# A change to a kernel

A Trainium2 kernel in raw Bass for eight cores. Each change is traced through the code before it is run; then its result is given, and at the end why.

## The inputs

The reference program's inputs, by name, type and shape, before any split over the cores:

~~~text
x: float32 [4, 512, 512]
ctx_2048: float32 [4, 512, 512]
L0_attn_Wq: float32 [512, 512]
L0_attn_bq: float32 [512]
L0_attn_Wk: float32 [512, 512]
L0_attn_bk: float32 [512]
L0_attn_Wv: float32 [512, 512]
L0_attn_bv: float32 [512]
L0_attn_Wo: float32 [512, 512]
L0_attn_bo: float32 [512]
L0_ffn_gate_w: float32 [2816, 512]
L0_ffn_down_w: float32 [512, 1408]
L0_ffn_gate_norm_w: float32 [512]
L0_ffn_down_norm_w: float32 [1408]
L1_attn_W_qkv: float32 [512, 6144]
L1_attn_conv_w: float32 [6144, 1, 4]
L1_attn_W_z: float32 [512, 2048]
L1_attn_W_b: float32 [512, 16]
L1_attn_W_a: float32 [512, 16]
L1_attn_dt_bias: float32 [16]
L1_attn_A_log: float32 [16]
L1_attn_norm_weight: float32 [128]
L1_attn_W_out: float32 [2048, 512]
L1_xattn_Wh: float32 [4, 128, 128]
L1_xattn_wg_w: float32 [512, 512]
L1_xattn_wo_w: float32 [512, 512]
L1_xattn_gn_gamma: float32 [512]
L1_xattn_gn_beta: float32 [512]
L1_ffn_Wc: float32 [1024, 512]
L1_ffn_temperature: float32 []
L1_ffn_genes: float32 [1024, 64]
L1_ffn_Wd: float32 [512, 64]
L1_ffn_Wu: float32 [512, 64]
L1_ffn_norm_w: float32 [512]
L1_ffn_scale: float32 []
~~~

## The kernel

This version passes the check below. Parts that the changes do not touch are left out, as marked.

~~~python
from contextlib import ExitStack
import numpy as np
import concourse.bass as bass
from concourse import mybir
F32 = mybir.dt.float32
BF16 = mybir.dt.bfloat16
ALU = mybir.AluOpType
ACT = mybir.ActivationFunctionType
AX = mybir.AxisListType
P = 128
CORES = 8
B, SEQ, D = 4, 512, 512
OWN = SEQ // CORES
# ... lines 14 to 16 left out
TILES = B * TPB
ROUND = 1.5 * 2.0 ** 23
FIRST_LEVEL = 5
(C_IDENT, C_AFTER, C_UPTO, C_NOTYET, C_HEADS, C_ONES) = range(6)
# ... lines 21 to 23 left out
class Steps:
    def __init__(self, sem, names):
        self.sem, self.names, self.last = sem, list(names), -1
        assert len(set(self.names)) == len(self.names)
    def start(self):
        return self.sem, len(self.names)
    def step(self, name):
        self.last = (self.last + 1) % len(self.names)
        assert self.names[self.last] == name, (self.names[self.last], name)
        return self.sem, 1
    def now(self, i, name):
        return self.sem, max(i * len(self.names) + len(self.names) + self.names.index(name) + 1, 1)
    def before(self, i, name):
        return self.now(i - 1, name)
def each(name, n):
    return [f"{name}{i}" for i in range(n)]
def wide(ap, n):
    return ap.unsqueeze(2).to_broadcast([ap.shape[0], ap.shape[1], n])
def linear_attention(nc, A, x_tok, squares, columns, psum):
    FIRST_BANK = 6
    with ExitStack() as ctx:
        def sb(name, shape, dt=F32):
            return ctx.enter_context(nc.sbuf_tensor("la_" + name, shape, dt))
# ... lines 47 to 50 left out
        x_t = [sb(f"x_t{d}", [P, KT, SEQ]) for d in range(2)]
        q_t, q_relu = sb("q_t", [P, KT, SEQ]), sb("q_relu", [P, KT, SEQ])
        k_lin, k_tok, v_tok = sb("k_lin", [P, TPB, D]), sb("k_tok", [P, TPB, D]), sb("v_tok", [P, TPB, KT, P + 1])
# ... lines 54 to 58 left out
        def sem(name):
            return ctx.enter_context(nc.semaphore("la_" + name))
        rows_in, x_t_in = sem("rows_in"), [sem(f"x_t_in{d}") for d in range(2)]
# ... lines 62 to 75 left out
        def _(sp):
# ... lines 77 to 89 left out
        def _(pe):
# ... lines 91 to 156 left out
        def _(act):
# ... lines 158 to 194 left out
        def _(pool):
# ... lines 196 to 211 left out
        def _(dve):
# ... lines 213 to 255 left out
def fetch_ternary(engine, A, raw, raw_in):
    for n in range(raw.shape[1]):
        src = A["gate_t"][n * P:(n + 1) * P, :] if n < KT else A["down_pieces"][n - KT]
        engine.dma_start(raw[:, n, :], src).then_inc(raw_in[n], 16)
def cross_attention(nc, A, x_tok, squares, columns, psum, raw, raw_in, w_tern, w_mean, inv_rms):
    G = P // 64
    with ExitStack() as ctx:
        def sb(name, shape, dt=F32):
            return ctx.enter_context(nc.sbuf_tensor("xa_" + name, shape, dt))
# ... lines 265 to 270 left out
        ident = squares[:, C_IDENT, :]
        groups = [(j, g) for j in range(KT) for g in range(G)]
        def sem(name):
            return ctx.enter_context(nc.semaphore("xa_" + name))
# ... lines 275 to 278 left out
        pe_turn = Steps(sem("pe_turn"), [f"turn{j}{g}" for j, g in groups])
# ... lines 280 to 287 left out
        _, N, WIDTH = w_tern.shape
# ... lines 289 to 298 left out
        def has(t):
            return 0 <= t < TILES
# ... lines 301 to 303 left out
        def _(sp):
# ... lines 305 to 312 left out
        def _(pool):
# ... lines 314 to 320 left out
            def add(t):
                pool.wait_ge(*scaled_did.now(t, "did"))
                pool.wait_ge(*mixed_did.now(t, "did"))
                pool.tensor_tensor(x_tok[:, t, :], x_tok[:, t, :], mixed[:, :], ALU.add).then_inc(*res_did.step("did"))
# ... lines 325 to 331 left out
        def _(pe):
            for e in (scored, pe_turn, pe_mix, pe_tern):
                pe.sem_inc(*e.start())
            def scores(t, j):
# ... lines 336 to 403 left out
        def _(act):
# ... lines 405 to 477 left out
        def _(dve):
# ... lines 479 to 501 left out
                dve.tensor_tensor(mixed[:, :], mix_bank[:, :], spread[:, :], ALU.mult).then_inc(*mixed_did.step("did"))
# ... lines 503 to 577 left out
def ternary_ffn(nc, A, x_tok, squares, columns, psum, w_tern, w_mean, inv_rms):
    INTER = A["down_t"].shape[0]
    IT = INTER // P
    CHUNK = INTER // 4
    S = 2
    with ExitStack() as ctx:
        def sb(name, shape, dt=F32):
            return ctx.enter_context(nc.sbuf_tensor("tf_" + name, shape, dt))
        gate_norm, down_norm = sb("gate_norm", [P, D]), sb("down_norm", [P, INTER])
        ident, live = sb("ident", [P, P], BF16), sb("live", [P, TILES])
        xn, xq = [sb(f"xn{s}", [P, D]) for s in range(S)], [sb(f"xq{s}", [P, D], BF16) for s in range(S)]
        xq_t = [sb(f"xq_t{s}", [P, KT, P], BF16) for s in range(S)]
        tanh = [sb(f"tanh{k}", [P, CHUNK]) for k in range(2)]
# ... lines 591 to 604 left out
        def sem(name):
            return ctx.enter_context(nc.semaphore("tf_" + name))
        norms_in, ident_ready, std_did, rstd_did, shift_did = (sem(n) for n in ("norms_in", "ident_ready", "std_did", "rstd_did", "shift_did"))
        PAIRS = TILES // S
# ... lines 609 to 617 left out
        dve_input, dve_gate, dve_output = (Steps(sem(n), names) for n, names in (
# ... lines 619 to 625 left out
        def has(i):
            return 0 <= i < PAIRS
        @block.sync
        def _(sp):
# ... lines 630 to 633 left out
        def _(pool):
# ... lines 635 to 662 left out
        def _(pe):
# ... lines 664 to 724 left out
        def _(act):
# ... lines 726 to 812 left out
        def _(dve):
# ... lines 814 to 863 left out
            def sums(i, s):
# ... lines 865 to 908 left out
            for t in range(DVE_TILES):
                dve.tensor_scalar(x_tok[:, t, :], x_tok[:, t, :], all_moments[:, t, 0:1], rstd[:, t:t + 1],
                                  ALU.subtract, ALU.mult)
def delta_attention(nc, A, x_tok, x_own, squares, columns, psum, later):
    H, C, S, TAPS, HP = 16, TPB, 2, 4, P // 2
    PAIRS = H * B // S
    Q, K, V, Z = range(4)
    HALO = OWN + TAPS - 1
    Z0 = 2 ** FIRST_LEVEL
    NB = P // Z0
# ... lines 919 to 924 stand in the diff
        x_t = outer.enter_context(nc.sbuf_tensor("da_x_t", [P, KT, B, SEQ], F32))
        sum_q = outer.enter_context(nc.sbuf_tensor("da_sum_q", [P, OWN_TILES, H], F32))
# ... lines 927 to 931 left out
        w_out = x_t[:, :, :, :].rearrange("p c b n -> p (c b) n")
        with ExitStack() as ctx:
            def sb(name, shape, dt=F32):
                return ctx.enter_context(nc.sbuf_tensor("da_" + name, shape, dt))
            def sem(name):
                return ctx.enter_context(nc.semaphore("da_" + name))
            def two(name, shape, dt=F32):
                return [sb(f"{name}{s}", shape, dt) for s in range(S)]
            ident = squares[:, C_IDENT, :]
            dt_bias, neg_a = sb("dt_bias", [P, H]), sb("neg_a", [P, H])
            taps = sb("taps", [P, H, 3 * TAPS])
# ... lines 943 to 949 stand in the diff
            v_feat, half_tanh = two("v_feat", [P, SEQ]), two("half_tanh", [P, SEQ])
            sums, eps_sums, inv_sums = (sb(n, [P, S, C]) for n in ("sums", "eps_sums", "inv_sums"))
# ... lines 952 to 962 stand in the diff
            outer_product = sb("outer_product", [BLOCKS, Z0 * Z0 // 4])
            p_t = [sb(f"p_t{d}", [P, S, OWN]) for d in range(2)]
            rest, delta, state, rhs = (two(n, [P, P]) for n in ("rest", "delta", "state", "rhs"))
            o_state = sb("o_state", [P, P])
            conv_q, square_q = sb("conv_q", [P, B, OWN]), sb("square_q", [P, B, OWN])
            q_own = [sb(f"q_own{d}", [P, B, OWN]) for d in range(HEADS)]
            z_gate = [sb(f"z_gate{d}", [P, OWN_TILES, P]) for d in range(HEADS)]
            project_bank, turn_bank = psum[0:2], psum[2]
            invert_bank, scan_bank, side_bank = psum[3:5], psum[5:7], psum[7]
            first, second = ([bank[:, n * P:(n + 1) * P] for bank in scan_bank] for n in range(2))
            within, recalled, scores = (side_bank[:, n * P:(n + 1) * P] for n in range(3))
# ... lines 974 to 988 stand in the diff
            pe_out = Steps(sem("pe_out"), ["out"])
            pe_query = Steps(sem("pe_query"), ["q", "z", "norms"])
            act_project = staged("act", "project", ["tap_k", "tanh_k", "tap_v", "tanh_v"])
            act_turn = staged("act", "turn", ["k_tok", "sums", "v_tok"])
            act_root = Steps(sem("act_root"), ["root"])
            act_invert = staged("act", "invert", ["yt5", "yt6"])
            act_side = Steps(sem("act_side"), each("decay", S))
            act_scan = staged("act", "scan", ["rest0", "rest1", "rest2", "delta"])
            act_query = Steps(sem("act_query"), ["tap", "tanh", "square", "tanh_z"])
# ... lines 998 to 1002 left out
            dve_invert = staged("dve", "invert", ["t5", "u5", "u_left", "u_right", "u_decay"])
            dve_scores = Steps(sem("dve_scores"), ["p_t"])
# ... lines 1005 to 1011 stand in the diff
            blocks_in_did, inverses_out = sem("blocks_in_did"), sem("inverses_out")
            grams_out, u_in = ([sem(f"{n}{d}") for d in range(2)] for n in ("grams_out", "u_in"))
            block = ctx.enter_context(nc.Block())
            def blocks(ap):
                return ap.rearrange("p (c n) -> p c n", n=P)
# ... lines 1017 to 1019 left out
            def has(i):
                return 0 <= i < PAIRS
            def at(i, s):
                return i // 2, i % 2 * 2 + s
            def chunks_of(i, s, ap):
                h, b = at(i, s)
                return ap[:, b * C:(b + 1) * C, h]
            def chunk_of(i, s, c, ap):
                h, b = at(i, s)
                return ap[:, b * C + c, h:h + 1]
            def own_rows(s):
                return slice(s * OWN, (s + 1) * OWN)
            def keys(i, s, c):
# ... lines 1033 to 1038 stand in the diff
                return scales[:, i % SCALES, s, which, c:c + 1]
            @block.sync
            def _(sp):
                sp.dma_start(w_ba, A["w_ba"].rearrange("(c p) n -> p c n", p=P)).then_inc(once_in, 16)
                sp.dma_start(dt_bias[:, :], A["dt_bias"].partition_broadcast(P)).then_inc(once_in, 16)
                sp.dma_start(neg_a[:, :], A["a_log"].partition_broadcast(P)).then_inc(once_in, 16)
                sp.dma_start(taps[:, :, :], A["conv"].rearrange("p (h k) -> p h k", h=H)).then_inc(once_in, 16)
                sp.dma_start(norm_col[:, :], A["norm_col"]).then_inc(once_in, 16)
                for b in range(B):
                    sp.dma_start(x_own[own_rows(b % S), b // S, :], x_tok[P - OWN:P, b * C + C - 1, :]).then_inc(own_in, 16)
                def weights_of(h):
                    if h >= 2:
                        sp.wait_ge(*pe_project[1].now(2 * (h - 2) + 1, "v"))
# ... lines 1052 to 1057 stand in the diff
                def grams_of(i):
                    for s in range(S):
                        sp.wait_ge(*dve_turn[s].now(i, "n_t"))
# ... lines 1061 to 1078 left out
                def inverse_of(i):
                    for s in range(S):
                        sp.wait_ge(*pe_scan[s].now(i - 2, "w3"))
# ... lines 1082 to 1086 left out
                    weights_of(h)
                sp.wait_ge(*act_pre.now(0, "decay"))
# ... lines 1089 to 1100 stand in the diff
                        blocks_of(it // 2)
                    if it % 2 == 1 and has(it - 2):
                        inverse_of(it - 2)
                sp.wait_ge(*pe_project[1].now(PAIRS - 1, "v"))
                sp.wait_ge(*pe_query.now(H - 1, "z"))
# ... lines 1106 to 1112 stand in the diff
                    if n >= 8:
                        pe.wait_ge(*(dve_pre if n % 2 else act_pre).now(0, f"x_t{n - 8}"))
                    for j in range(C):
                        mm = pe.transpose(psum[n % 8][:, j * P:(j + 1) * P], x_tok[:, b * C + j, c * P:(c + 1) * P], ident)
                    mm.then_inc(*pe_pre.step(f"x_t{n}"))
                pe.wait_ge(*act_pre.now(0, f"x_t{TILES - 2}"))
                pe.wait_ge(*dve_pre.now(0, f"x_t{TILES - 1}"))
                def gates_and_decays():
# ... lines 1121 to 1126 left out
                    pe.wait_ge(*act_pre.now(0, "ba_rows"))
                    for c in range(C):
                        mm = pe.transpose(psum[7][:, c * P:(c + 1) * P], ba_rows[:, c * P:(c + 1) * P], ident)
                    mm.then_inc(*pe_pre.step("turn_ba"))
                def decay_sums():
                    pe.wait_ge(*dve_pre.now(0, "g_log"))
                    for out, which in ((psum[4][:, 0:TILES * H], C_UPTO), (psum[4][:, TILES * H:2 * TILES * H], C_AFTER),
                                       (psum[5][:, 0:TILES * H], C_ONES)):
# ... lines 1135 to 1141 stand in the diff
                        if c == 0 and n == 0:
                            pe.wait_ge(w_in[h % 2], 16 * (h // 2 + 1))
                            pe.wait_ge(*dve_project[s].now(i - 1, "tap_v3"))
                            if s == 0:
                                pe.wait_ge(*(dve_query.now(i // 2, "tap3") if i % 2 else dve_query.now(i // 2 - 1, "z_gate")))
                        elif c == 0:
                            pe.wait_ge(*dve_project[s].now(i, "tap_k3"))
                        mm = pe.matmul(project_bank[s][:, :], weights[h % 2][:, c, K + n, :], x_t[:, c, b, :],
# ... lines 1150 to 1163 left out
                def turn_v(i, s):
                    pe.wait_ge(*dve_project[s].now(i, "silu_v"))
                    pe.wait_ge(*(act_turn[0].now(i, "v_tok") if s else dve_turn[1].now(i, "n_t")))
                    for c in range(C):
                        mm = pe.transpose(turn_bank[:, c * P:(c + 1) * P], v_feat[s][:, c * P:(c + 1) * P], ident)
                    mm.then_inc(*pe_turn[s].step("v"))
                def norms(h):
                    pe.wait_ge(*act_query.now(h, "square"))
                    for t in range(OWN_TILES):
# ... lines 1173 to 1191 stand in the diff
                        pe.wait_ge(*dve_turned.now(i, "t"))
                        pe.wait_ge(*dve_invert[s].now(i - 1, "u_decay"))
                    else:
                        pe.wait_ge(*dve_invert[s].now(i, "u5"))
                    for left, right in pairs_of(l):
                        for c in range(C):
                            mm = pe.matmul(out[right, c * z:(c + 1) * z], n_t(i, s)[left, c, right], t_[left, s, c, 0:z],
                                           start=True, stop=True)
                    mm.then_inc(*pe_invert[s].step(f"yt{l}"))
                def off_both(i, s, l):
# ... lines 1202 to 1204 left out
                    if l == 5:
                        _, right = pairs_of(l)[0]
                        for c in range(C):
                            pe.matmul(out[right, (C + c) * z:(C + c + 1) * z], u[right, c, right], y[s][right, c, :],
                                      start=True, stop=True)
                    for left, right in pairs_of(l):
                        for c in range(C):
                            mm = pe.matmul(out[left, C * HP + c * z:C * HP + (c + 1) * z], y[s][right, c, :],
# ... lines 1213 to 1219 stand in the diff
                        mm = pe.matmul(scores[:, own_rows(s)], keys(i, s, C - 1), q_own[h % HEADS][:, b, :], start=True, stop=True)
                    mm.then_inc(*pe_scores.step("qk"))
                def weigh(i, s, c):
                    if c:
                        pe.wait_ge(*dve_scan[s].now(i, f"rhs{c}"))
                    else:
                        pe.wait_ge(*dve_invert[s].now(i, "u_decay"))
                        pe.wait_ge(*act_turn[s].now(i, "v_tok"))
                        pe.wait_ge(*act_scan[s].now(i - 1, "delta"))
                    pe.matmul(second[s], inverse(i, s)[:, c, :], rhs[s][:, :] if c else v_tok[i % VALUES][:, s, 0, :],
                              start=True, stop=True).then_inc(*pe_scan[s].step(f"w{c}"))
                def grow(i, s, c):
                    pe.wait_ge(*act_scan[s].now(i, f"rest{c}"))
                    pe.matmul(first[s], k_tok[i % TOKENS][:, s, c, :], rest[s][:, :], start=True, stop=True) \
                        .then_inc(*pe_scan[s].step(f"grow{c}"))
                def recall(i, s, c):
                    pe.wait_ge(*dve_scan[s].now(i, f"state{c - 1}"))
# ... lines 1237 to 1245 stand in the diff
                        pe.matmul(within[own_rows(s), :], p_t[i % 2][:, s, :], delta[s][:, :], start=True, stop=True)
                        mm = pe.matmul(recalled[own_rows(s), :], q_own[h % HEADS][:, b, :], state[s][:, :], start=True, stop=True)
                    mm.then_inc(*pe_out.step("out"))
                def own_queries(h):
                    pe.wait_ge(*dve_project[0].now(2 * h, "tap_v3"))
                    for c in range(KT):
                        mm = pe.matmul(query_bank[:, 0:B * HALO].rearrange("p (b n) -> p b n", b=B), weights[h % 2][:, c, Q, :],
                                       x_t[:, c, :, SEQ - HALO:SEQ], start=c == 0, stop=c == KT - 1)
# ... lines 1254 to 1263 left out
                for it in range(PAIRS + SOLVED + 1):
# ... lines 1265 to 1272 left out
                    if it == SOLVED:
                        pe.wait_ge(own_in, 32 * B)
                    products(0, 0, 0, 1)
                    scan(r, weigh, 0)
                    products(0, 0, 2, 3)
# ... lines 1278 to 1292 stand in the diff
                    products(0, 1, 0, 1)
                    scan(r, recall, 2)
# ... lines 1295 to 1299 left out
                    scan(r, grow, 2)
                    scan(n, off_both, 5)
# ... lines 1302 to 1309 stand in the diff
                        gram(a, 1)
                    scan(n, off_left, 6)
                    if has(a):
                        if a % 2 == 0:
                            own_queries(a // 2)
                        else:
# ... lines 1316 to 1321 stand in the diff
                        norms(a // 2)
                    if has(n):
                        queries(n)
                    if has(a):
                        turn_v(a, 0)
            @block.scalar
# ... lines 1328 to 1335 stand in the diff
                def gates_and_decays():
                    act.wait_ge(once_in, 80)
                    act.activation(neg_a[:, :], neg_a[:, :], ACT.Exp).then_inc(*act_pre.step("neg_a"))
                    act.wait_ge(*pe_pre.now(0, "ba"))
                    act.activation(ba_rows, psum[6][:, :], ACT.Copy).then_inc(*act_pre.step("ba_rows"))
                    act.wait_ge(*pe_pre.now(0, "turn_ba"))
                    act.activation(gains[:, 0, :, :].rearrange("p (b c) h -> p b c h", b=B),
                                   psum[7][:, :].rearrange("p (c b n) -> p b c n", c=C, b=B)[:, :, :, 0:H],
                                   ACT.Tanh, scale=0.5).then_inc(*act_pre.step("tanh"))
                    act.wait_ge(*dve_pre.now(0, "g_in"))
                    act.activation(g_abs[:, :, :], g_in[:, :, :], ACT.Abs).then_inc(*act_pre.step("abs"))
                    act.wait_ge(*act_pre.now(0, "abs"))
                    act.activation(g_exp[:, :, :], g_abs[:, :, :], ACT.Exp, scale=-1.0).then_inc(*act_pre.step("exp"))
                    act.wait_ge(*act_pre.now(0, "exp"))
                    act.activation(g_abs[:, :, :], g_exp[:, :, :], ACT.Ln, bias=columns[:, V_ONE:V_ONE + 1]) \
# ... lines 1351 to 1360 stand in the diff
                    if n == 0:
                        act.wait_ge(*pe_scan[s].now(i - KEYS, "state_k3"))
                    else:
                        act.wait_ge(*pe_turn[s].now(i - 1, "v"))
                    act.activation(v_feat[s][:, :] if n else k_feat[i % KEYS][:, s, :], project_bank[s][:, :], ACT.Copy,
                                   scale=taps[:, h, (K + n) * TAPS + 3:(K + n) * TAPS + 4]).then_inc(*act_project[s].step(f"tap_{name}"))
                def tanh(i, s, n, name):
# ... lines 1368 to 1390 left out
                def turned_v(i, s):
                    act.wait_ge(*pe_turn[s].now(i, "v"))
                    act.wait_ge(*dve_scan[s].now(i - VALUES, "rhs3"))
                    act.wait_ge(*act_root.now(i, "root"))
                    for c in range(C):
                        did = act.activation(v_tok[i % VALUES][:, s, c, :], turn_bank[:, c * P:(c + 1) * P], ACT.Copy,
# ... lines 1397 to 1405 stand in the diff
                    for left, right in pairs_of(l):
                        did = act.activation(y[right, :, :], invert_bank[s][right, 0:C * z].rearrange("p (c n) -> p c n", n=z),
                                             ACT.Copy, scale=-1.0)
                    did.then_inc(*act_invert[s].step(f"yt{l}"))
                def weighted(i, s, c):
                    act.wait_ge(*pe_scan[s].now(i, f"w{c}"))
# ... lines 1412 to 1503 left out
                squared_output(PAIRS - 1)
            @block.gpsimd
            def _(pool):
                for e in (pool_pre, pool_solve, pool_output, pool_decay):
                    pool.sem_inc(*e.start())
                for d in range(2):
                    pool.memset(u_both[d][:, :, :, :], 0.0).then_inc(*pool_pre.step(f"zero{d}"))
# ... lines 1511 to 1520 stand in the diff
                    pool.memset(blocks_inv[:, :, :], 0.0).then_inc(*pool_solve.step("clear"))
                    pool.wait_ge(*pool_solve.now(h, "clear"))
# ... lines 1523 to 1552 left out
            def _(dve):
# ... lines 1554 to 1560 left out
                    dve.tensor_scalar(neg_a[:, :], neg_a[:, :], -1.0, None, ALU.mult).then_inc(*dve_pre.step("neg_a"))
# ... lines 1562 to 1583 left out
                def conv_taps(i, s, n, name):
                    h, _ = at(i, s)
# ... lines 1586 to 1600 left out
                    dve.tensor_copy(sum_q[:, :, h], norm_sums).then_inc(*dve_query.step("norms"))
# ... lines 1602 to 1629 left out
                def new(s, rows, at, z):
                    return invert_bank[s][rows, at:at + C * z].rearrange("p (c n) -> p c n", n=z)
                def double5(i, s):
                    z = Z0
                    dve.wait_ge(*pe_invert[s].now(i, "uu5"))
                    left, right = pairs_of(5)[0]
                    dve.tensor_copy(t_[right, s, :, left], new(s, right, C * z, z)).then_inc(*dve_invert[s].step("t5"))
                    for left, right in pairs_of(5):
                        did = dve.tensor_copy(inverse(i, s)[left, :, right], new(s, left, C * HP, z))
                    did.then_inc(*dve_invert[s].step("u5"))
                def decayed_left(i, s):
# ... lines 1641 to 1654 stand in the diff
                    dve.wait_ge(*pe_out.now(i - 2, "out"))
# ... lines 1656 to 1662 stand in the diff
                        dve.wait_ge(*(act_query.now(h, "tap") if k == 1 else dve_query.now(h, f"tap{k - 1}")))
                        dve.scalar_tensor_tensor(conv_q[:, :, :], query_bank[:, 0:B * HALO].rearrange("p (b n) -> p b n", b=B)
                                                 [:, :, 3 - k:HALO - k], taps[:, h, Q * TAPS + 3 - k:Q * TAPS + 4 - k],
                                                 conv_q[:, :, :], ALU.mult, ALU.add).then_inc(*dve_query.step(f"tap{k}"))
                def silu_q(h):
                    dve.wait_ge(*act_query.now(h, "tanh"))
# ... lines 1669 to 1740 left out
def delta_outputs(nc, A, x_own, gated, sum_o, sum_q, norm_col, w_out, w_out_in, squares, columns, psum, held):
    H, T = gated.shape[2], OWN_TILES
    with ExitStack() as ctx:
        def sb(name, shape, dt=F32):
            return ctx.enter_context(nc.sbuf_tensor("do_" + name, shape, dt))
        def sem(name):
            return ctx.enter_context(nc.semaphore("do_" + name))
# ... lines 1748 to 1758 left out
        def _(sp):
            held.fetch(sp, A)
        @block.tensor
        def _(pe):
# ... lines 1763 to 1777 left out
        def _(act):
# ... lines 1779 to 1794 left out
        def _(dve):
# ... lines 1796 to 1825 left out
class RetentionTables:
    def __init__(self, nc, ctx, A):
        def sb(name, shape):
            return ctx.enter_context(nc.sbuf_tensor("rt_" + name, shape, F32, side="right"))
# ... lines 1830 to 1835 left out
        def sem(name):
            return ctx.enter_context(nc.semaphore("rt_" + name))
# ... lines 1838 to 1840 left out
        for dst, src in ((self.w_h, A["wh"]), (self.w_h_t, A["wh_t"])):
# ... lines 1842 to 1849 left out
        for dst, src in ((self.w_gate, A["wg"]), (self.w_o, A["wo2"])):
            engine.dma_start(dst[:, :, :], src.rearrange("(c p) n -> p c n", p=P)).then_inc(self.rest_in, 16)
        for dst, src in ((self.gamma, A["gn_gamma"]), (self.beta, A["gn_beta"])):
            engine.dma_start(dst[:, :], src.partition_broadcast(P)).then_inc(self.rest_in, 16)
def retention(nc, A, x_own, squares, columns, psum, held, tables, inv_rms):
    H, T, S = D // P, OWN_TILES, B // OWN_TILES
    w_h, w_h_t, mask, ctx_t, ctx_tok = held.w_h, held.w_h_t, held.mask, held.ctx_t, held.ctx_tok
    w_gate, w_o, gamma, beta = held.w_gate, held.w_o, held.gamma, held.beta
    with ExitStack() as ctx:
        def sb(name, shape, dt=F32):
            return ctx.enter_context(nc.sbuf_tensor("rt_" + name, shape, dt))
        def sem(name):
            return ctx.enter_context(nc.semaphore("rt_" + name))
        x_t, q_t, q_back = sb("x_t", [P, KT, T * P]), sb("q_t", [P, H, T * P]), sb("q_back", [P, H, T * P])
# ... lines 1864 to 1867 left out
        ident = squares[:, C_IDENT, :]
        pe_x, act_x, dve_x = Steps(sem("pe_x"), each("turn", T)), Steps(sem("act_x"), ["turn0"]), Steps(sem("dve_x"), ["turn1"])
        pe_q, act_q, dve_q = Steps(sem("pe_q"), ["q0", "q1", "back0", "back1"]), Steps(sem("act_q"), ["q0", "back0"]), Steps(sem("dve_q"), ["q1", "back1"])
        pe_score, pe_mix, pe_out = (Steps(sem(n), ["did"]) for n in ("pe_score", "pe_mix", "pe_out"))
# ... lines 1872 to 1880 left out
        def _(sp):
            tables.fetch(sp, A)
        @block.tensor
        def _(pe):
# ... lines 1885 to 1903 left out
            def scores(h):
# ... lines 1905 to 1959 left out
        def _(act):
# ... lines 1961 to 1995 left out
        def _(dve):
# ... lines 1997 to 2044 left out
class GeneTables:
    def __init__(self, nc, ctx, A):
        def sb(name, shape):
            return ctx.enter_context(nc.sbuf_tensor("gt_" + name, shape, F32))
# ... lines 2049 to 2062 left out
def gene_ffn(nc, A, x_own, squares, columns, psum, tables, inv_rms):
    GENES, GD = A["genes"].shape
    ROUNDS, S = 4, OWN_TILES
    MARK = -3.0e38
    with ExitStack() as ctx:
        def sb(name, shape, dt=F32):
            return ctx.enter_context(nc.sbuf_tensor("gf_" + name, shape, dt))
        def sem(name):
            return ctx.enter_context(nc.semaphore("gf_" + name))
        def two(name, shape):
            return [sb(f"{name}{s}", shape) for s in range(S)]
        w_c, genes, w_down, w_up, norm, scalars = (tables.w_c, tables.genes, tables.w_down, tables.w_up, tables.norm, tables.scalars)
        w_c_in, weights_in, genes_in = tables.w_c_in, tables.weights_in, tables.genes_in
        xn, x_t = two("xn", [P, D]), two("x_t", [P, KT, P])
        logits, left, top = two("logits", [P, GENES]), two("left", [P, GENES]), two("top", [P, ROUNDS, 8])
# ... lines 2078 to 2082 left out
        ident = squares[:, C_IDENT, :]
# ... lines 2084 to 2099 left out
        def _(sp):
# ... lines 2101 to 2106 left out
        def _(pe):
# ... lines 2108 to 2147 left out
        def _(act):
# ... lines 2149 to 2181 left out
        def _(dve):
# ... lines 2183 to 2250 left out
def decoder(nc, A):
    with ExitStack() as ctx:
        def sb(name, shape, scope=ctx):
            return scope.enter_context(nc.sbuf_tensor(name, shape, F32))
        squares, columns = sb("squares", [P, N_SQUARES, P]), sb("columns", [P, N_COLUMNS])
        x_own = sb("x_own", [P, OWN_TILES, D])
        psum = [ctx.enter_context(nc.psum_tensor(f"bank{i}", [P, 512], F32)) for i in range(8)]
        with ExitStack() as whole:
            x_tok = sb("x_tok", [P, TILES, D], whole)
            linear_attention(nc, A, x_tok, squares, columns, psum)
            with ExitStack() as fetched:
                pieces, width = KT + 2, A["gate_t"].shape[1]
                w_tern = fetched.enter_context(nc.sbuf_tensor("w_tern", [P, pieces, width], BF16))
# ... lines 2264 to 2273 left out
def constants():
    i = np.arange(P)
    row, col = i[:, None], i[None, :]
    squares = np.zeros((P, N_SQUARES, P), np.float32)
# ... lines 2278 to 2288 left out
def by_core(core):
    order = window(core)
    decay = np.exp(-np.arange(SEQ, dtype=np.float32) / np.float32(SEQ)).astype(np.float32)[order]
# ... lines 2292 to 2300 left out
def window(core):
    end = (core + 1) * OWN
# ... lines 2303 to 2310 left out
def kernel(**inputs):
    from concourse.bass_utils import run_bass_kernel_spmd
    inputs = {k: np.asarray(v) for k, v in inputs.items()}
# ... lines 2314 to 2316 left out
    for core in range(CORES):
        own = {**by_core(core), **lay_out_window(inputs["x"], inputs["ctx_2048"], core)}
# ... lines 2319 to 2322 left out
def lay_out_window(x, ctx, core):
    end = (core + 1) * OWN
# ... lines 2325 to 2354 left out
~~~

## The check

Each version is built for the chip and then run in the instruction-level simulator with its race detector on. The run must end, and the outputs must be finite and agree with the reference within bounds. A version can fail by a data race, a semaphore race, a deadlock, NaN or inf, wrong values, a read of memory that it has not written, or a refusal by the build. The simulator fills memory that was never written with NaN and refuses most reads of bytes that still belong to an earlier tile.

## Change 1, to the kernel above

~~~diff
--- before.py
+++ after.py
@@ -919,6 +919,7 @@
     BLOCKS = S * NB * S * C
     grams = nc.dram_tensor("da_grams", (S, NB, S * C, Z0, Z0), F32, kind="Internal").ap()
     inverses = nc.dram_tensor("da_inverses", (S, NB, S * C, Z0, Z0), F32, kind="Internal").ap()
+    sums_dram = nc.dram_tensor("da_decay_sums", (TILES, H, P), F32, kind="Internal").ap()
     KEYS, TOKENS, VALUES, GRAMS, SCALES, HEADS = 5, 5, 4, 4, 8, 3
     SOLVED = 3
     with ExitStack() as outer:
@@ -943,7 +944,7 @@
             gains = sb("gains", [P, 2, TILES, H])
             g_log, neg_decay, decay_end = (sb(n, [P, TILES, H]) for n in ("g_log", "neg_decay", "decay_end"))
             own_decay = sb("own_decay", [P, OWN_TILES, H])
-            ident_b, notyet_b = sb("ident_b", [P, P], BF16), sb("notyet_b", [P, P], BF16)
+            cum = sb("cum", [P, TILES, H])
             weights = two("weights", [P, KT, 4, P])
             k_feat = [sb(f"k_feat{d}", [P, S, SEQ]) for d in range(KEYS)]
             k_tok, v_tok = ([sb(f"{n}{d}", [P, S, C, P]) for d in range(deep)] for n, deep in (("k_tok", TOKENS), ("v_tok", VALUES)))
@@ -952,11 +953,12 @@
             root = [sb(f"root{d}", [P, S, C]) for d in range(2)]
             scales = sb("scales", [P, SCALES, S, 2, C])
             squared, squared_o = sb("squared", [P, C, P]), sb("squared_o", [P, P])
-            gm, d_t = two("gm", [P, C, P]), two("d_t", [P, C, P])
+            diff = [sb(f"diff{d}", [P, S, C, P]) for d in range(2)]
             t_, y32, y64 = sb("t", [P, S, C, HP]), two("y32", [P, C, Z0]), two("y64", [P, C, HP])
             u_both = [sb(f"u{d}", [P, S, C, P]) for d in range(2)]
             g_in, g_abs, g_exp, decay = (k_tok[3][:, n // 2, n % 2 * 2:n % 2 * 2 + 2, :].rearrange("p c n -> p (c n)")
                                          .rearrange("p (c h) -> p c h", h=H) for n in range(4))
+            cum_rows = k_tok[4][:, 0, 0:2, :]
             w_ba = v_tok[3][:, 0, 0, :].rearrange("p (c n) -> p c n", c=KT)
             ba_rows = v_tok[3][:, 1, :, :].rearrange("p c n -> p (c n)")
             blocks_in, blocks_inv = (sb(n, [BLOCKS, Z0, Z0]) for n in ("blocks_in", "blocks_inv"))
@@ -974,15 +976,14 @@
             norm_sums = side_bank[:, 3 * P:3 * P + OWN_TILES]
             query_bank = project_bank[0]
             once_in, w_in = sem("once_in"), [sem(f"w_in{d}") for d in range(2)]
-            pe_pre = Steps(sem("pe_pre"), each("x_t", TILES) + ["ba", "turn_ba", "sums"])
-            act_pre = Steps(sem("act_pre"), ["ident_b", "notyet_b"] + each("x_t", TILES)[0::2] + ["neg_a", "ba_rows", "tanh", "abs", "exp", "log", "decay", "to_end", "end"])
+            pe_pre = Steps(sem("pe_pre"), each("x_t", TILES) + ["ba", "turn_ba", "sums", "turn_cum"])
+            act_pre = Steps(sem("act_pre"), each("x_t", TILES)[0::2] + ["neg_a", "ba_rows", "tanh", "abs", "exp", "log", "decay", "cum", "to_end", "end", "cum_rows"])
             dve_pre = Steps(sem("dve_pre"), each("x_t", TILES)[1::2] + ["own", "neg_a", "g_in", "beta", "g_sum", "g_log", "neg_decay", "beta_rest"])
-            own_in = sem("own_in")
+            own_in, rows_in = sem("own_in"), sem("rows_in")
             def staged(engine, stage, names):
                 return [Steps(sem(f"{engine}_{stage}{s}"), names) for s in range(S)]
             pe_project, pe_turn = staged("pe", "project", ["k", "v"]), staged("pe", "turn", ["k", "gram", "v"])
             pe_invert = staged("pe", "invert", ["yt5", "uu5", "yt6", "uu6"])
-            pe_side = Steps(sem("pe_side"), each("decay", S))
             pe_scores = Steps(sem("pe_scores"), ["qk"])
             pe_scan = staged("pe", "scan", ["w0", "grow0", "state_k1", "w1", "grow1", "state_k2", "w2", "grow2",
                                             "state_k3", "w3"])
@@ -1005,7 +1006,7 @@
             dve_output = Steps(sem("dve_output"), ["o"])
             dve_scan = staged("dve", "scan", ["state0", "rhs1", "state1", "rhs2", "state2", "rhs3"])
             dve_query = Steps(sem("dve_query"), ["tap1", "tap2", "tap3", "silu", "z_gate", "norms"])
-            pool_decay = Steps(sem("pool_decay"), each("gm", S))
+            pool_decay = Steps(sem("pool_decay"), [f"{n}{s}" for s in range(S) for n in ("low", "diff")])
             pool_pre = Steps(sem("pool_pre"), ["zero0", "zero1", "zero_t"])
             pool_output = Steps(sem("pool_output"), ["gated"])
             pool_solve = Steps(sem("pool_solve"), ["clear", "eye"] + [f"{n}{j}" for j in range(Z0 - 1, 0, -1) for n in ("outer", "row")])
@@ -1033,6 +1034,8 @@
                 return k_feat[i % KEYS][:, s, c * P:(c + 1) * P]
             def inverse(i, s):
                 return u_both[i % 2][:, s]
+            def d_t(i, s):
+                return diff[i % 2][:, s]
             def n_t(i, s):
                 return n_both[i % GRAMS][:, s]
             def gain(i, s, c, which):
@@ -1052,6 +1055,12 @@
                         sp.wait_ge(*pe_query.now(h - 2, "z"))
                     sp.dma_start(weights[h % 2][:, :, :, :].rearrange("p c j n -> p (c j n)"), A["qkvz"][h]) \
                         .then_inc(w_in[h % 2], 16)
+                def rows_of(i):
+                    h, b = at(i, 0)
+                    sp.wait_ge(*dve_scores.now(i - 2, "p_t"))
+                    sp.wait_ge(rows_in, 32 + 16 * i)
+                    sp.dma_start(diff[i % 2][:, :, :, :].rearrange("p s c n -> p (s c) n"),
+                                 sums_dram[b * C:(b + S) * C, h, :].partition_broadcast(P)).then_inc(rows_in, 16)
                 def diagonal(ap, n):
                     some = slice(n * Z0, (n + 1) * Z0)
                     return ap[some, :, :, some].rearrange("p s c n -> p (s c) n")
@@ -1089,12 +1098,18 @@
                 for b in range(B):
                     sp.dma_start(own_decay[own_rows(b % S), b // S, :], decay[P - OWN:P, b * C + C - 1, :]) \
                         .then_inc(own_in, 16)
+                sp.wait_ge(*act_pre.now(0, "cum_rows"))
+                for n in range(2):
+                    sp.dma_start(sums_dram[n * TILES // 2:(n + 1) * TILES // 2, :, :].rearrange("t h p -> (t h) p"), cum_rows[:, n, :]) \
+                        .then_inc(rows_in, 16)
                 for it in range(PAIRS + 2):
                     if it % 2 == 0 and 2 <= it // 2 + 1 < H:
                         weights_of(it // 2 + 1)
                     if it % 2 == 1 and has(it - 3):
                         inverses_of(it // 2 - 1)
                         inverse_of(it - 3)
+                    if has(it - 2):
+                        rows_of(it - 2)
                     if has(it):
                         grams_of(it)
                     if it % 2 == 1 and has(it):
@@ -1106,7 +1121,7 @@
                 sp.dma_start(w_out, A["w_out"].rearrange("(h p) n -> p h n", p=P)).then_inc(w_out_in, 16)
             @block.tensor
             def _(pe):
-                for e in (pe_pre, *pe_project, *pe_turn, *pe_invert, pe_side, pe_scores, *pe_scan, pe_out, pe_query):
+                for e in (pe_pre, *pe_project, *pe_turn, *pe_invert, pe_scores, *pe_scan, pe_out, pe_query):
                     pe.sem_inc(*e.start())
                 for n in range(TILES):
                     b, c = divmod(n, KT)
@@ -1135,7 +1150,12 @@
                         mm = pe.matmul(out, squares[:, which, :], g_log[:, :, :].rearrange("p c h -> p (c h)"),
                                        start=True, stop=True)
                     mm.then_inc(*pe_pre.step("sums"))
-                pe.wait_ge(*act_pre.now(0, "notyet_b"))
+                def turn_sums():
+                    pe.wait_ge(*act_pre.now(0, "end"))
+                    for n in range(2):
+                        mm = pe.transpose(psum[5][:, n * P:(n + 1) * P],
+                                          cum[:, n * TILES // 2:(n + 1) * TILES // 2, :].rearrange("p c h -> p (c h)"), ident)
+                    mm.then_inc(*pe_pre.step("turn_cum"))
                 def project(i, s, n, steps):
                     h, b = at(i, s)
                     for c in steps:
@@ -1173,19 +1193,6 @@
                         mm = pe.matmul(norm_sums[:, t:t + 1], square_q[:, t * S:(t + 1) * S, :].rearrange("p b n -> p (b n)"),
                                        squares[:, C_ONES, 0:1], start=True, stop=True)
                     mm.then_inc(*pe_query.step("norms"))
-                def decays(i, s):
-                    pe.wait_ge(*pool_decay.now(i, f"gm{s}"))
-                    if s:
-                        pe.wait_ge(*act_side.now(i, "decay0"))
-                    else:
-                        pe.wait_ge(*act_side.now(i - 1, "decay1"))
-                        pe.wait_ge(*dve_output.now(i - 2, "o"))
-                        pe.wait_ge(*dve_scores.now(i - 1, "p_t"))
-                        pe.wait_ge(*dve_query.now(min((i + SOLVED) // 2, H) - 1, "norms"))
-                    pe.matmul(side_bank[:, :], squares[:, C_AFTER, :], gm[s][:, :, :].rearrange("p c n -> p (c n)"),
-                              start=True, stop=False)
-                    pe.matmul(side_bank[:, C * P - OWN:C * P], ident_b[:, :], notyet_b[:, P - OWN:P], start=False, stop=True) \
-                        .then_inc(*pe_side.step(f"decay{s}"))
                 def off_left(i, s, l):
                     out, z = invert_bank[s], 2 ** l
                     if l == 5:
@@ -1213,7 +1220,6 @@
                                            u[right, c, right], start=True, stop=True)
                     mm.then_inc(*pe_invert[s].step(f"uu{l}"))
                 def queries(i):
-                    pe.wait_ge(*act_side.now(i, "decay1"))
                     pe.wait_ge(*dve_query.now(i // 2, "silu"))
                     for s in range(S):
                         h, b = at(i, s)
@@ -1237,9 +1243,7 @@
                     pe.matmul(first[s], keys(i, s, c), state[s][:, :], start=True, stop=True) \
                         .then_inc(*pe_scan[s].step(f"state_k{c}"))
                 def outputs(i):
-                    pe.wait_ge(*act_side.now(min(i + 1, PAIRS - 1), "decay1"))
                     pe.wait_ge(*dve_scores.now(i, "p_t"))
-                    pe.wait_ge(*dve_output.now(i - 1, "o"))
                     for s in range(S):
                         h, b = at(i, s)
                         pe.wait_ge(*act_scan[s].now(i, "delta"))
@@ -1278,15 +1282,14 @@
                     scan(r, grow, 0)
                     if it == 0:
                         decay_sums()
-                        pe.wait_ge(*act_pre.now(0, "end"))
+                        turn_sums()
+                        pe.wait_ge(*act_pre.now(0, "cum_rows"))
                     products(1, 0, 0, 1)
                     scan(r, recall, 1)
                     products(1, 0, 2, 3)
                     scan(r, weigh, 1)
                     if has(a - 1):
                         turn_v(a - 1, 1)
-                    if has(n):
-                        decays(n, 0)
                     scan(r, grow, 1)
                     if has(a):
                         turn_k(a, 0)
@@ -1302,8 +1305,6 @@
                     if has(a):
                         turn_k(a, 1)
                     scan(r, recall, 3)
-                    if has(n):
-                        decays(n, 1)
                     products(1, 1, 0, 1)
                     scan(r, weigh, 3)
                     if has(a):
@@ -1316,6 +1317,9 @@
                             own_gates(a // 2)
                     scan(n, off_both, 6)
                     products(1, 1, 2, 3)
+                    pe.wait_ge(*dve_output.now(r - 1, "o"))
+                    pe.wait_ge(*dve_scores.now(min(n, PAIRS) - 1, "p_t"))
+                    pe.wait_ge(*dve_query.now(min(it // 2, H) - 1, "norms"))
                     if has(r):
                         outputs(r)
                     if has(a) and a % 2 == 1:
@@ -1328,8 +1332,6 @@
             def _(act):
                 for e in (act_pre, *act_project, *act_turn, act_root, *act_invert, act_side, *act_scan, act_query, act_output, act_squared):
                     act.sem_inc(*e.start())
-                act.activation(ident_b[:, :], squares[:, C_IDENT, :], ACT.Copy).then_inc(*act_pre.step("ident_b"))
-                act.activation(notyet_b[:, :], squares[:, C_NOTYET, :], ACT.Copy).then_inc(*act_pre.step("notyet_b"))
                 for n in range(0, TILES, 2):
                     act.wait_ge(*pe_pre.now(0, f"x_t{n}"))
                     act.activation(x_t[:, n % KT, n // KT, :], psum[n % 8][:, :], ACT.Copy).then_inc(*act_pre.step(f"x_t{n}"))
@@ -1351,10 +1353,13 @@
                         .then_inc(*act_pre.step("log"))
                 def decay_sums():
                     act.wait_ge(*pe_pre.now(0, "sums"))
-                    for dst, src, name in ((decay[:, :, :], psum[4][:, 0:TILES * H], "decay"),
-                                           (gains[:, 1, :, :], psum[4][:, TILES * H:2 * TILES * H], "to_end"),
-                                           (decay_end[:, :, :], psum[5][:, 0:TILES * H], "end")):
-                        act.activation(dst.rearrange("p c h -> p (c h)"), src, ACT.Exp).then_inc(*act_pre.step(name))
+                    for dst, src, func, name in ((decay[:, :, :], psum[4][:, 0:TILES * H], ACT.Exp, "decay"),
+                                                 (cum[:, :, :], psum[4][:, 0:TILES * H], ACT.Copy, "cum"),
+                                                 (gains[:, 1, :, :], psum[4][:, TILES * H:2 * TILES * H], ACT.Exp, "to_end"),
+                                                 (decay_end[:, :, :], psum[5][:, 0:TILES * H], ACT.Exp, "end")):
+                        act.activation(dst.rearrange("p c h -> p (c h)"), src, func).then_inc(*act_pre.step(name))
+                    act.wait_ge(*pe_pre.now(0, "turn_cum"))
+                    act.activation(cum_rows[:, :, :].rearrange("p n t -> p (n t)"), psum[5][:, 0:2 * P], ACT.Copy).then_inc(*act_pre.step("cum_rows"))
                 def tap(i, s, n, name):
                     h, _ = at(i, s)
                     act.wait_ge(*pe_project[s].now(i, name))
@@ -1397,9 +1402,8 @@
                                              scale=root[i % 2][:, s, c:c + 1])
                     did.then_inc(*act_turn[s].step("v_tok"))
                 def expo(i, s):
-                    act.wait_ge(*pe_side.now(i, f"decay{s}"))
-                    act.wait_ge(*dve_scores.now(i - 1, "p_t"))
-                    act.activation(d_t[s][:, :, :], blocks(side_bank[:, :]), ACT.Exp).then_inc(*act_side.step(f"decay{s}"))
+                    act.wait_ge(*pool_decay.now(i, f"diff{s}"))
+                    act.activation(d_t(i, s), d_t(i, s), ACT.Exp).then_inc(*act_side.step(f"decay{s}"))
                 def off_left(i, s, l):
                     act.wait_ge(*pe_invert[s].now(i, f"yt{l}"))
                     z, y = 2 ** l, (y32 if l == 5 else y64)[s]
@@ -1511,10 +1515,16 @@
                 pool.memset(t_[:, :, :, :], 0.0).then_inc(*pool_pre.step("zero_t"))
                 pool.wait_ge(*dve_pre.now(0, "g_log"))
                 def decays(i):
+                    h, _ = at(i, 0)
+                    pool.wait_ge(rows_in, 32 + 16 * (i + 1))
                     for s in range(S):
-                        pool.wait_ge(*pe_side.now(i - 1, f"decay{s}"))
-                        pool.tensor_tensor(gm[s][:, :, :], squares[:, C_UPTO, :].unsqueeze(1).to_broadcast([P, C, P]),
-                                           wide(chunks_of(i, s, g_log), P), ALU.mult).then_inc(*pool_decay.step(f"gm{s}"))
+                        for c in range(C):
+                            did = pool.tensor_scalar(diff[i % 2][:, s, c, :], diff[i % 2][:, s, c, :], chunk_of(i, s, c, cum), 0.0,
+                                                     ALU.subtract, ALU.min)
+                        did.then_inc(*pool_decay.step(f"low{s}"))
+                        pool.wait_ge(*pool_decay.now(i, f"low{s}"))
+                        own = diff[i % 2][:, s, C - 1, P - OWN:P]
+                        pool.tensor_tensor(own, own, squares[:, C_NOTYET, P - OWN:P], ALU.min).then_inc(*pool_decay.step(f"diff{s}"))
                 def solve(h):
                     if h:
                         pool.wait_ge(inverses_out, 16 * h)
@@ -1641,14 +1651,14 @@
                     u = inverse(i, s)
                     dve.wait_ge(*dve_invert[s].now(i, "u5"))
                     dve.wait_ge(*act_side.now(i, f"decay{s}"))
-                    dve.tensor_tensor(u[:, :, 0:HP], u[:, :, 0:HP], d_t[s][:, :, 0:HP], ALU.mult).then_inc(*dve_invert[s].step("u_left"))
+                    dve.tensor_tensor(u[:, :, 0:HP], u[:, :, 0:HP], d_t(i, s)[:, :, 0:HP], ALU.mult).then_inc(*dve_invert[s].step("u_left"))
                 def double6(i, s):
                     u = inverse(i, s)
                     dve.wait_ge(*pe_invert[s].now(i, "uu6"))
                     left, right = pairs_of(6)[0]
-                    dve.tensor_tensor(u[right, :, right], u[right, :, right], d_t[s][right, :, right], ALU.mult) \
+                    dve.tensor_tensor(u[right, :, right], u[right, :, right], d_t(i, s)[right, :, right], ALU.mult) \
                         .then_inc(*dve_invert[s].step("u_right"))
-                    dve.tensor_tensor(u[left, :, right], new(s, left, C * HP, HP), d_t[s][left, :, right], ALU.mult) \
+                    dve.tensor_tensor(u[left, :, right], new(s, left, C * HP, HP), d_t(i, s)[left, :, right], ALU.mult) \
                         .then_inc(*dve_invert[s].step("u_decay"))
                 def end_invert(i):
                     dve.wait_ge(*pe_scores.now(i, "qk"))
@@ -1656,7 +1666,7 @@
                     dve.wait_ge(*act_output.now(i - 1, "o_state"))
                     dve.wait_ge(*act_side.now(i, "decay1"))
                     for s in range(S):
-                        did = dve.tensor_tensor(p_t[i % 2][:, s, :], scores[:, own_rows(s)], d_t[s][:, C - 1, P - OWN:P], ALU.mult)
+                        did = dve.tensor_tensor(p_t[i % 2][:, s, :], scores[:, own_rows(s)], d_t(i, s)[:, C - 1, P - OWN:P], ALU.mult)
                     did.then_inc(*dve_scores.step("p_t"))
                 def taps_q(h):
                     for k in (1, 2, 3):
~~~

### Trace

**Step 1: the hunks in order.**
- A new DRAM tensor `sums_dram` (16, 16, 128).
- `ident_b` and `notyet_b` go; `cum` [P,16,16] comes.
- `gm` and `d_t` go; `diff` [P,2,4,128] ×2 comes. `cum_rows` aliases `k_tok[4][:, 0, 0:2, :]`.
- Step lists: `turn_cum`, `cum` and `cum_rows` are added, `pe_side` goes, `rows_in` is added, and `pool_decay` becomes low0, diff0, low1, diff1.
- Helper `d_t(i, s)`; SP `rows_of`, two stores, one call per trip.
- PE: `turn_sums` is added, `decays` goes, waits leave `queries` and `outputs`, and three waits now precede `outputs(r)`.
- ACT: `decay_sums` is extended; `expo` works in place in SBUF.
- Pool: `decays` subtracts and takes minima. DVE: four reads use `d_t(i, s)`.

**Step 2: the arithmetic.** The removed matmul gave, at [j,i], the sum of g over j<k≤i, or 0 for i≤j. Now `cum` is the C_UPTO product, the inclusive sum whose Exp is `decay`. The row value cum[i] minus the scalar cum[j] is the same sum for i>j. For i<j and g≤0 it is non-negative and `ALU.min` with 0.0 gives 0. The exp there is 1, as before. NOTYET was added on the last 64 columns of chunk C-1; taking the minimum with it keeps a non-positive difference where it is 0 and masks where it is very negative. The constant's own lines are left out. fp32 cancellation is around 1e-5 for sums of order 100, so the values agree.

**Step 3: shapes.** `n * TILES // 2` gives 0 and 8. Eight tiles × 16 heads = 128 columns, transposed to rows (t h). The stores put [128,128] into `sums_dram[0:8]` and `[8:16]`. For i=1, `at(1,0)` = (0,2), so rows 8:16 of head 0 are read, [8,128] broadcast to [P,8,128]. The destination (s c) n has s=0 for batch 2, matching `chunk_of(i, s, c, cum)`. Last, i=31: head 15, rows 8:16.

**Step 4: prologue order.** ACT copies `cum`, then `to_end`, then `end`. PE waits for `end`, so its transpose into psum[5] follows ACT's read of that bank, and `cum` is written. ACT waits for `turn_cum`, PE waits for `cum_rows` before further work. Neither circles: ACT's `end` needs only `sums`. Step names are issued in list order. `cum_rows` has a legal fp32 SBUF destination.

**Step 5: is `rows_in` met by different increments?** The two stores raise it to 32, and `rows_of(0)` waits for 32, which needs both complete. It then becomes 48. `rows_of(1)` waits for 48 before issuing its own +16. Pool waits for 48, 64, ..., 544 for i=31. Never more than one load is in flight, so each threshold has one meaning. DRAM write before read is closed by the same 32.

**Step 6: could `k_tok[4]` be overwritten before the stores have read it?** Pair 4 writes it on ACT. `expo(0)` waits for Pool `diff0`, behind rows_in ≥ 48, hence after the stores. ACT's loop is left out; `expo(0)` belongs to trip 3 and the turn of pair 4 to trip 4. DVE's `u_decay` of pair 0 also hangs on it. The printed lines show no contrary order.

**Step 7: reuse of `diff[i % 2]`.** `rows_of(i)` waits `dve_scores.now(i - 2, "p_t")`. The readers of pair i-2 are `u_left`, `u_right`, `u_decay` and `p_t`, all on DVE. DVE is strict FIFO and `p_t` is last; it waits for `qk`, issued after the trip's inversion. Its wait for `act_side decay1` covers ACT, which covers Pool. On Pool, `low` is waited before the overlapping min, so the eight cores are ordered. `cum` reaches Pool through cum_rows and rows_in. A pointer scalar with an immediate, all in SBUF, is ordinary on Pool.

**Step 8: bank psum[7] without the `decays` waits.** Writers now are `outputs(r)`, `norms`, `queries(n)`. From the old indices n = it-3 and r = it-4. The three waits ask for o(r-1), p_t(n-1) and norms(it//2-1).
- it=0: negative pairs, met by the start increments (`max(..., 1)`).
- it=2: norms(0), written on trip 1. it=4: o(-1), p_t(0), norms(1), the latter written on trip 3.
- Last, it=35: n=32, p_t(31), norms(15), o(30), then outputs(31).

These cover all readers of the preceding trip, the same three that `decays(n, 0)` waited on: with i=n it asked o(n-2), p_t(n-1), norms((n+3)//2-1). Can PE write `scores` while DVE reads `within` of the same trip? `outputs(r)`, `norms`, `queries(n)` stood in this order before, and the readers of o and norms had to finish before the next `decays`. They therefore could not have leaned on a later `pe_side` step. Their own waits are in left-out lines; the diff does not change them. The removed ACT-side waits guarded only `expo`'s read of this bank, which no longer exists. Single start/stop matmuls need no kept has_written bits.

**Step 9: deadlock through SP.** `rows_of(i)` runs on SP trip i+2, before `grams_of(i+2)`. It needs p_t(i-2), from PE trip i+1. The inverse of pair i-2 is fetched on SP trip i or i+1, before it. Pool `decays(2h+1)` now needs SP past `inverses_of(h)`, thus `solve(h)`. Does Pool, whose loop is left out, run `solve(h)` first? Formerly `gm1` of 2h+1 waited on `decay1` of pair 2h, which PE issued after `off_both(2h, 5)`, and that needs `solve(h)`'s inverse. So `solve(h)` had to come first already. `decays(2h)` needs only SP trips up to 2h+2, whose waits end with PE trip 2h+1; `weights_of` there asks project v of pair 2h+1 and query z of head h. No cycle appears. For i=0 the old wait was free; now it needs gram work of trips 0 and 1, which uses no decay.

**Step 10: space and neighbours.** Removed 4096+4096+512 B; added 8192+1024 B, so 512 B per partition of growth. DVE operand pairs `u[right]` and `d_t[right]` start in one quadrant. No printed line still names `gm`, `pe_side` or `notyet_b`.

**Step 11: weighing.** The riskiest new access is the broadcast load over `diff[i % 2]`. It is closed by `sp.wait_ge(*dve_scores.now(i - 2, "p_t"))`, with bank 7 closed by the three waits before `outputs(r)`. Remaining doubt lies in the left-out ACT, DVE and Pool loops. A pass is expected.

Verdict before the run: it passes the check (chance of passing: 82 in 100).

### Result

The version was refused by the build.

~~~text
AssertionError: tensor_tensor on nc.gpsimd: min with in0 dt.float32, in1 dt.float32 and out dt.float32 has no Pool-engine datapath: with a floating-point out the Pool engine runs only pow, or add, subtract and mult on floating-point inputs (neuron-cc: NCC_IBIR766 "the Pool engine only supports pow/add/subtract/mult for float TensorTensor", or NCC_IXCG966 / NCC_IXCG083 when in0 is a 32- or 64-bit integer); use nc.vector.tensor_tensor
  line 2280, in decoder: held = delta_attention(nc, A, x_tok, x_own, squares, columns, psum, ctx)
  line 1509, in delta_attention: @block.gpsimd
  line 1555, in _: decays(2 * h)
  line 1527, in decays: pool.tensor_tensor(own, own, squares[:, C_NOTYET, P - OWN:P], ALU.min).then_inc(*pool_decay.step(f"diff{s}"))
~~~

## Trying a fix

The message refuses line 1527, reached from `decays(2 * h)` at line 1555: a `tensor_tensor` on `nc.gpsimd` with `ALU.min`, where in0, in1 and out are all float32. For a float out a `tensor_tensor` on the Pool engine runs only pow, or add, subtract and mult on floating-point inputs. Step 7 checked the ordering of this instruction, not its operation. The change set it off with the line that masks `own` by `ALU.min` against `squares[:, C_NOTYET, P - OWN:P]`. The `tensor_scalar` with `ALU.subtract, ALU.min` comes earlier in `decays` and was accepted. A repair that keeps the mask on Pool has to apply it with an operation Pool has. The removed PE code added NOTYET to the sums in PSUM, so `ALU.add` restores that arithmetic. Moving the instruction to DVE, as the message suggests, would need a new semaphore list and new waits. No other printed Pool `tensor_tensor` uses min.

~~~diff
--- before.py
+++ after.py
@@ -1525,5 +1525,5 @@
                         pool.wait_ge(*pool_decay.now(i, f"low{s}"))
                         own = diff[i % 2][:, s, C - 1, P - OWN:P]
-                        pool.tensor_tensor(own, own, squares[:, C_NOTYET, P - OWN:P], ALU.min).then_inc(*pool_decay.step(f"diff{s}"))
+                        pool.tensor_tensor(own, own, squares[:, C_NOTYET, P - OWN:P], ALU.add).then_inc(*pool_decay.step(f"diff{s}"))
                 def solve(h):
                     if h:
~~~

Add is on the message's list. After the first minimum the difference is non-positive; adding 0 keeps it, and adding the large negative mask gives an exponential of about zero, as the removed matmul did. Counts, operands and space stay the same. The DVE block was not yet built, and nothing has run, so a fault in the left-out loops or in the new `rows_in` ordering may still show. A pass is the likelier outcome. Chance of passing: 82 in 100.

The patched version passed the check.

The run confirms that the patched version builds, runs to the end and agrees with the reference; it was not run on a chip. The patch cures the fault for the check: Pool gets an operator that it has, and the mask stays on Pool with its order and overlap unchanged. Nothing of the change is given up. That `C_NOTYET` holds 0 or a large negative value is a guess at left-out lines, made in the forecast.

## Why change 1 failed

The deciding rule comes from the message: with a floating-point output, a Pool `tensor_tensor` has a datapath for few operators, and `min` is not among them. Before the change, Pool only multiplied here, in the `gm` line, and the mask was added by a matmul on PE, so the rule was never touched. The refusal came while the program was being built, so nothing ran.

On a chip. The build refuses this version, so no program exists and nothing reaches a chip.

The trace in hindsight. Step 7 went wrong. It visited this very pair of instructions and settled only the order of the Q7 cores ("On Pool, `low` is waited before the overlapping min") and the pointer scalar of the `tensor_scalar`, called "ordinary on Pool". It did not ask whether a float32 `tensor_tensor` with `ALU.min` exists on Pool. Step 2 treated the minimum as arithmetic only, and step 10 checked space, quadrants and stale names, but no operator against its engine. The printed code gave a hint: the other Pool `tensor_tensor` calls printed use `ALU.add` in `add(t)` and `ALU.mult` in the removed `gm` line. That is no proof; the rule itself is in the message.

Step 11 placed the remaining doubt in the left-out loops, although the refused call stands in a printed line, and its expected pass was wrong. Step 2 also notes that NOTYET was added before the change; the patched version adds it again, now to the difference after its minimum with 0. Step 9, which found no cycle through SP, agrees with the run of the patched version, which ended.

To carry over. When a change gives a Pool `tensor_tensor` a new operator, check the operator together with the dtypes: for a floating-point output only pow, or add, subtract and mult on floating-point inputs, build, and acceptance of `ALU.min` in a Pool `tensor_scalar` says nothing about the two-tensor form.
